# Query-major score pass regrouped into 64-query blocks: ten causal units per batch instead of twelve, with the mask, the maxima and the shift rows re-laid to match

A Trainium2 kernel in raw Bass, reviewed for correctness before it was run.

## The reference

~~~python
import numpy as np
import jax
import jax.numpy as jnp
def _softmax(x, axis=-1):
    return jax.nn.softmax(x, axis=axis)
def _gelu(x):
    return jax.nn.gelu(x, approximate=True)
def _silu(x):
    return jax.nn.silu(x)
def _sigmoid(x):
    return jax.nn.sigmoid(x)
def _layernorm(x, axis=-1, eps=1e-05):
    m = jnp.mean(x, axis=axis, keepdims=True)
    v = jnp.var(x, axis=axis, keepdims=True)
    return (x - m) / jnp.sqrt(v + eps)
def _scatter_add(tgt, idx, src, axis=0):
    return tgt.at[idx].add(src)
def _segment_sum(src, seg, n):
    return jax.ops.segment_sum(src, seg, n)
kernel_name = 'mk_sandwich_d1_jaxref_r8_51b853'
def setup_inputs(seed: int=0):
    np.random.seed(seed)
    _w = jnp.asarray
    def _L0_attn_setup():
        import jax, jax.numpy as jnp
        import numpy as np
        import math
        D_MODEL = 128
        NUM_HEADS = 16
        D_HEAD = D_MODEL // NUM_HEADS
        BATCH = 4
        SEQ = 256
        def _trunc_normal(key, shape, sd):
            return sd * jax.random.truncated_normal(key, -3.0, 3.0, shape, dtype=jnp.float32)
        key = jax.random.key(seed)
        kx, kq, kk, kv, ko = jax.random.split(key, 5)
        sd = (2.0 / (NUM_HEADS * D_HEAD + D_MODEL)) ** 0.5
        x = jax.random.normal(kx, (BATCH, SEQ, D_MODEL), dtype=jnp.float32)
        WQ = _trunc_normal(kq, (NUM_HEADS, D_HEAD, D_MODEL), sd)
        WK = _trunc_normal(kk, (NUM_HEADS, D_HEAD, D_MODEL), sd)
        WV = _trunc_normal(kv, (NUM_HEADS, D_HEAD, D_MODEL), sd)
        WO = _trunc_normal(ko, (NUM_HEADS, D_MODEL, D_HEAD), sd)
        return {'x': x, 'WQ': WQ, 'WK': WK, 'WV': WV, 'WO': WO}
    _L0_attn_in = _L0_attn_setup()
    def _L0_ffn_setup():
        import jax, jax.numpy as jnp
        import numpy as np
        E, D, F = (8, 128, 512)
        B, S = (4, 256)
        def _layernorm(x, g, b, eps=1e-05):
            mu = jnp.mean(x, axis=-1, keepdims=True)
            var = jnp.var(x, axis=-1, keepdims=True)
            return (x - mu) * jax.lax.rsqrt(var + eps) * g + b
        key = jax.random.key(seed)
        ks = jax.random.split(key, 5)
        return {'input_features': jax.random.normal(ks[0], (B, S, D), jnp.float32), 'centroids': jax.random.normal(ks[1], (E, D), jnp.float32) * 0.1, 'ln_g': jnp.ones((E, D), jnp.float32), 'ln_b': jnp.zeros((E, D), jnp.float32), 'w1': jax.random.normal(ks[2], (E, F, D), jnp.float32) * (1.0 / np.sqrt(D).astype(np.float32)), 'b1': jnp.zeros((E, F), jnp.float32), 'w2': jax.random.normal(ks[3], (E, D, F), jnp.float32) * (1.0 / np.sqrt(F).astype(np.float32)), 'b2': jnp.zeros((E, D), jnp.float32)}
    _L0_ffn_in = _L0_ffn_setup()
    _d = {'L0_attn_x': _L0_attn_in['x'], 'L0_attn_WQ': _L0_attn_in['WQ'], 'L0_attn_WK': _L0_attn_in['WK'], 'L0_attn_WV': _L0_attn_in['WV'], 'L0_attn_WO': _L0_attn_in['WO'], 'L0_ffn_centroids': _L0_ffn_in['centroids'], 'L0_ffn_ln_g': _L0_ffn_in['ln_g'], 'L0_ffn_ln_b': _L0_ffn_in['ln_b'], 'L0_ffn_w1': _L0_ffn_in['w1'], 'L0_ffn_b1': _L0_ffn_in['b1'], 'L0_ffn_w2': _L0_ffn_in['w2'], 'L0_ffn_b2': _L0_ffn_in['b2']}
    _x0 = _d['L0_attn_x']
    _d['L0_attn_x'] = jax.random.normal(jax.random.fold_in(jax.random.key(seed), 1), (16, 256, 128), dtype=_x0.dtype)
    del _x0
    return _d
def reference(L0_attn_x, L0_attn_WQ, L0_attn_WK, L0_attn_WV, L0_attn_WO, L0_ffn_centroids, L0_ffn_ln_g, L0_ffn_ln_b, L0_ffn_w1, L0_ffn_b1, L0_ffn_w2, L0_ffn_b2):
    def _L0_attn_ref(x, WQ, WK, WV, WO):
        import jax, jax.numpy as jnp
        import numpy as np
        import math
        D_MODEL = 128
        NUM_HEADS = 16
        D_HEAD = D_MODEL // NUM_HEADS
        BATCH = 4
        SEQ = 256
        def _trunc_normal(key, shape, sd):
            return sd * jax.random.truncated_normal(key, -3.0, 3.0, shape, dtype=jnp.float32)
        Q = jnp.einsum('bsd,hkd->bhsk', x, WQ)
        K = jnp.einsum('bsd,hkd->bhsk', x, WK)
        V = jnp.einsum('bsd,hkd->bhsk', x, WV)
        d_k = Q.shape[-1]
        scores = jnp.einsum('bhqd,bhkd->bhqk', Q, K) / math.sqrt(d_k)
        seq_len = x.shape[-2]
        causal = jnp.tril(jnp.ones((seq_len, seq_len), dtype=bool))
        scores = jnp.where(causal, scores, -jnp.inf)
        probs = jax.nn.softmax(scores, axis=-1)
        attn = jnp.einsum('bhqk,bhkv->bhqv', probs, V)
        return jnp.einsum('bhsv,hdv->bsd', attn, WO)
    def _L0_ffn_ref(input_features, centroids, ln_g, ln_b, w1, b1, w2, b2):
        import jax, jax.numpy as jnp
        import numpy as np
        E, D, F = (8, 128, 512)
        B, S = (4, 256)
        def _layernorm(x, g, b, eps=1e-05):
            mu = jnp.mean(x, axis=-1, keepdims=True)
            var = jnp.var(x, axis=-1, keepdims=True)
            return (x - mu) * jax.lax.rsqrt(var + eps) * g + b
        Bf, Sf, Df = input_features.shape
        x = input_features.reshape(-1, Df)
        aff = x @ centroids.T
        assign = jnp.argmax(aff, axis=1)
        order = jnp.argsort(assign)
        xs = x[order]
        es = assign[order]
        alpha = jax.nn.sigmoid(jnp.take_along_axis(aff[order], es[:, None], axis=1))
        nE = centroids.shape[0]
        y = jnp.zeros_like(xs)
        for e in range(nE):
            h = _layernorm(xs, ln_g[e], ln_b[e])
            h = jax.nn.relu(h @ w1[e].T + b1[e])
            ye = xs + h @ w2[e].T + b2[e]
            y = y + jnp.where((es == e)[:, None], ye, 0.0)
        out_sorted = alpha * y + (1.0 - alpha) * xs
        inv = jnp.argsort(order)
        return out_sorted[inv].reshape(Bf, Sf, Df)
    x = L0_attn_x
    x = x + _layernorm(_L0_attn_ref(_layernorm(x, axis=-1), L0_attn_WQ, L0_attn_WK, L0_attn_WV, L0_attn_WO), axis=-1)
    x = x + _layernorm(_L0_ffn_ref(_layernorm(x, axis=-1), L0_ffn_centroids, L0_ffn_ln_g, L0_ffn_ln_b, L0_ffn_w1, L0_ffn_b1, L0_ffn_w2, L0_ffn_b2), axis=-1)
    return x
_drawn_inputs = setup_inputs
def setup_inputs(seed=0):
    import zlib
    import numpy as np
    out = dict(_drawn_inputs(seed))
    spreads = {'L0_ffn_ln_g': (1.0, 0.2),
     'L0_ffn_ln_b': (0.0, 0.368),
     'L0_ffn_b1': (0.0, 0.375),
     'L0_ffn_b2': (0.0, 0.271)}
    factors = {}
    for name, (base, spread) in spreads.items():
        noise = np.random.default_rng([zlib.crc32(name.encode()), seed]).standard_normal(out[name].shape)
        drawn = base * np.exp(spread * noise) if base else spread * noise
        out[name] = jnp.asarray(drawn.astype(out[name].dtype))
    for name, factor in factors.items():
        out[name] = (out[name] * factor).astype(out[name].dtype)
    return out
~~~

## The kernel before

This version passed the check below.

Parts that the change does not touch are left out, as marked.

~~~python
from contextlib import ExitStack
import numpy as np
import concourse.bass as bass
from concourse import mybir
ALU = mybir.AluOpType
ACT = mybir.ActivationFunctionType
AX_X = mybir.AxisListType.X
F32 = mybir.dt.float32
BF16 = mybir.dt.bfloat16
I32 = mybir.dt.int32
U32 = mybir.dt.uint32
P = 128
EPS = 1e-5
NEG = -1e30
class Nth:
    def __init__(self, k):
        self.k = k
    def plus(self, n):
        return Nth(self.k + n)
    def times(self, a, b=0):
        return a * self.k + b
    def turns(self, ring, a, b=0):
# ... lines 23 to 30 left out
def sandwich_kernel(nc, x, attn_w, w1x, w2t, b2, cent_t, out):
    B, SEQ, D = x.shape
    NH = 16
    DH = D // NH
    E = w1x.shape[0]
    F = w2t.shape[1] // E
    NT = B * SEQ // P
    FC = F // P
    FX = F + 2 + FC
    assert w1x.shape[2] == FX
    NG = NH // 4
    SCALE = float(DH) ** -0.5
    ST = NT + E - 1
    TOK, GATE, EPSV, BIAS, RSTD, GAIN = range(D, D + 6)
    ROW = D + 6
    CAP = (NT + 1) * P
    BASE = P * P
    assert (E - 1) * (NT + 1) + NT - P <= 2 * P
    assert D == P and SEQ == 2 * P and B % 2 == 0
    RING = 3
    UB, XR, OR, WR, ZR = 3, 14, 4, 4, 4
    LEAD = 4
    NPAIR = 6
    SHIFT = P - 2
    xs_dram = nc.dram_tensor("xs_rows", (E * CAP + P, ROW), F32, kind="Internal").ap()
    qk_dram = nc.dram_tensor("qk_parts", (RING, 2, 3, DH, NH, SEQ), BF16, kind="Internal").ap()
    with ExitStack() as ctx:
        def sb(name, shape, dt=F32):
            return ctx.enter_context(nc.sbuf_tensor(name, shape, dt))
        def ps(name, shape, dt=F32):
            return ctx.enter_context(nc.psum_tensor(name, shape, dt))
        def sem(name):
            return ctx.enter_context(nc.semaphore(name))
        wat = sb("wat", [P, 4, D])
        w1s = sb("w1s", [P, WR, FX])
        w2_tab = sb("w2_tab", [P, E * FC * D])
        b2_tab = sb("b2_tab", [P, E * D])
        cent = sb("cent", [P, E])
        ident = sb("ident", [P, P])
        identb = sb("identb", [P, P], BF16)
        causal = sb("causal", [P, 4, P], BF16)
        before = sb("before", [P, P])
        beforeb = sb("beforeb", [P, P], BF16)
        ones = sb("ones", [P, P])
        onesb = sb("onesb", [P, P], BF16)
        mhalf = sb("mhalf", [P, NT])
        x_all = sb("x_all", [P, NT, D])
        pay = sb("pay", [P, RING, 2, ROW])
        fill = sb("fill", [P, ROW])
        fill_at = sb("fill_at", [P, 1], I32)
        mvx = sb("mvx", [P, NT, 2])
        vex = sb("vex", [P, NT])
        rsx = sb("rsx", [P, NT])
        nbx = sb("nbx", [P, NT])
        stx = sb("stx", [P, NT, 6])
        xn = sb("xn", [P, RING, 2, D])
        xnT = sb("xnT", [P, RING, SEQ])
        qkp = sb("qkp", [P, RING, 6, SEQ], BF16)
        res1 = sb("res1", [P, 2, SEQ])
        aug = sb("aug", [P, 2 * RING * NH * SEQ], BF16)
        augv = aug[:, :].rearrange("p (s r h t) -> p s r h t", s=2, r=RING, h=NH)
        qaug, kaug = augv[:, 0], augv[:, 1]
        nmf = sb("nmf", [P, RING, NH, 2])
        nmp = sb("nmp", [P, RING, 2, 2, 16], BF16)
        nmT = sb("nmT", [32, RING, 2, P], BF16)
        vaug = sb("vaug", [P, RING, 2, NH, 32])
        p0 = sb("p0", [P, 2, 4, SEQ])
        p1 = sb("p1", [P, 2, 4, P])
        oT = sb("oT", [P, 4, SEQ])
        rden = sb("rden", [P, 2, NH])
        on = sb("on", [P, 2, NH, DH])
        onT = sb("onT", [P, SEQ])
        yb = sb("yb", [P, RING, 2, D])
        st_ln = sb("st_ln", [P, 2, 2, 6])
        mv_y = sb("mv_y", [P, 2, 2])
# ... lines 106 to 142 left out
        def carve(table, *shapes):
# ... lines 144 to 146 left out
            for shape in shapes:
# ... lines 148 to 154 left out
                at += n
            return views
        (xs,) = carve(x_all, (XR, ROW))
        nh, nT, hs, zb, zf, zn, zo = carve(vaug, (2, D), (2, P), (2, FC, P), (2, D), (ZR, D), (2, D), (OR, D))
        stz = sb("stz", [P, 2, 6])
        mvz = sb("mvz", [P, ZR, 2])
        vez = sb("vez", [P, ZR])
        rsz = sb("rsz", [P, ZR])
        nbz = sb("nbz", [P, ZR])
        S = ps("S", [P, 2, 512])
        ST0 = ps("ST0", [P, 4, SEQ])
        ST1 = ps("ST1", [P, 4, P])
        O = ps("O", [P, 2, 2, SEQ])
        M = ps("M", [P, 512])
        names = ("w_attn w_cent w_ffn x_in x_next x_rest qzero kone ids_r consts pmem vmem vones "
                 "st_x agg_x ve_x rs_x nb_x xn_r xnT_r xnT_d qk_r hi_d r1_d mid_d parts_d "
                 "v_r v_d s_r red nm_hi nm_d shT_r sh_d st0_r st1_r exp0 exp1 sel0 sel1 pv o_ev "
                 "otr_r rden_d on_d onT_r onT_d y_r y_d "
                 "ln_st ln_ag ln_ve ln_rs x2_d fT_r wo_st wo_ag wo_d cm_r cm_d am_d fT_d ar_r ar_d id_in "
                 "ln_sh chosen ex_d al_p al_d run_d pw_d pf_d pos_d total_r tl ends_d rt pads "
                 "nh_d xsT_r nT_d h_r ha_d hd_d z_r zb_d zf_d st_z agg_z ve_z rs_z nb_z zn_d zo_d").split()
        s = {n: sem(n) for n in names}
        qk_w = [sem(f"qk_w{p}") for p in range(RING)]
        aug_in = [sem(f"aug_in{p}") for p in range(RING)]
        sh_in = [sem(f"sh_in{h}") for h in (0, 1)]
        FIRST_SCAT = (UB + 1 - 2) % RING
        scat = [sem(f"scat{p}") for p in range(RING)]
        w1_in = [sem(f"w1_in{p}") for p in range(WR)]
        xs_in = [sem(f"xs_in{p}") for p in range(XR)]
        out_s = [sem(f"out_s{p}") for p in range(OR)]
        STATS = [(0, 2), (2, 2 * RING), (2 * RING, 4 * RING), (4 * RING, NT // 2 + 2 * RING), (NT // 2 + 2 * RING, NT)]
        block = ctx.enter_context(nc.Block())
        LAST = B - 1
        def part(p, c):
            return qkp[:, p, c:6 - c:5 - 2 * c, :]
        NA = FC // 2
        def hidden(p, c):
            if c < NA:
                return S[:, p, c * P:(c + 1) * P]
            return ST0[:, 2 * p:2 * p + 2].rearrange("p a n -> p (a n)")[:, (c - NA) * P:(c - NA + 1) * P]
        def iterations(eng, step):
            for i in range(B + 4):
                step(Nth(i))
        def tiles(eng, step):
            for k in range(-3, ST + 5):
                step(Nth(k))
        def tile(t, stage):
            n = t.plus(stage)
            return n if 0 <= n.k < ST else None
        def column(t, n):
            return w1s[:, t.slot(WR), F + n:F + n + 1]
        def expert(eng, t):
            return eng.value_load(t.pick(eidx)[0:1], min_val=0, max_val=E - 1)
        def at(i, stage):
            b = i.plus(stage)
            return b if 0 <= b.k <= LAST else None
        def pad(eng, experts):
            for e in experts:
                end = eng.value_load(ends[0:1, e:e + 1], min_val=e * CAP, max_val=(e + 1) * CAP - P)
                eng.dma_start(xs_dram[bass.ds(end, P), :], fill[:, :]).then_inc(s["pads"], 16)
        @block.sync
        def _(sp):
# ... lines 217 to 221 left out
            def parts_out(b):
                p = b.slot(RING)
                sp.wait_ge(s["parts_d"], b.times(1, 1))
                if b.follows(RING):
                    sp.wait_ge(aug_in[p], b.turns(RING, 96))
                sp.dma_start(qk_dram[p].rearrange("s c d h t -> (d h) (s c) t"), qkp[:, p]).then_inc(qk_w[p], 16)
            def parts_in(b):
# ... lines 229 to 233 left out
                for n in (3, 2, 1):
                    rows = n * DH
                    sp.dma_start(qaug[row:row + rows, p], qk_dram[p, 0, 0:n].rearrange("c d h t -> (c d) h t"))\
                        .then_inc(aug_in[p], 16)
                    sp.dma_start(kaug[row:row + rows, p], qk_dram[p, 1, 3 - n:3].rearrange("c d h t -> (c d) h t"))\
                        .then_inc(aug_in[p], 16)
                    row += rows
            def shift(b, half):
                p = b.slot(RING)
                sp.wait_ge(s["sh_d"], b.times(2, half + 1))
                if b.follows(RING):
                    sp.wait_ge(s["st1_r"], b.times(NG, -NG * (RING - 1)))
                sp.dma_start(qaug[SHIFT:P, p, 8 * half:8 * half + 8].rearrange("c h (q t) -> c (h q) t", t=P),
                             nmT[:, p, half]).then_inc(sh_in[half], 16)
            parts_out(Nth(0))
            sp.wait_ge(s["qzero"], 1)
            sp.wait_ge(s["kone"], 1)
            parts_in(Nth(0))
            parts_out(Nth(1))
            sp.wait_ge(s["qzero"], 3)
            sp.wait_ge(s["kone"], 3)
            parts_in(Nth(1))
            shift(Nth(0), 0)
            def step(i):
                if b := at(i, 0):
                    shift(b, 1)
                if b := at(i, 2):
                    parts_out(b)
                if b := at(i, 2):
# ... lines 263 to 309 left out
        def _(pool):
            g = nc.gpsimd
            two_ones = float(np.array([0x3F803F80], np.uint32).view(np.float32)[0])
            g.memset(ident[:, :], 0.0).then_inc(s["pmem"], 1)
            g.memset(mhalf[:, :], -0.5).then_inc(s["consts"], 1)
            pool.wait_ge(s["pmem"], 1)
            g.affine_select(out=ident[:, :], in_=ident[:, :], compare_op=ALU.not_equal, fill=1.0, base=0,
                            pattern=[[-1, P]], channel_multiplier=1).then_inc(s["consts"], 1)
            def power_x(n):
                lo, hi = STATS[n]
                pool.wait_ge(s["ve_x"], n + 1)
                g.tensor_tensor(rsx[:, lo:hi], vex[:, lo:hi], mhalf[:, lo:hi], op=ALU.pow).then_inc(s["rs_x"], 1)
            pool.wait_ge(s["consts"], 2)
            power_x(0)
            power_x(1)
            g.memset(kaug[:, 0].bitcast(F32), two_ones).then_inc(s["kone"], 1)
            def low(b):
                p = b.slot(RING)
                pool.wait_ge(s["mid_d"], b.times(1, 1))
                if b.follows(RING):
                    pool.wait_ge(qk_w[p], b.turns(RING, 16))
                g.tensor_tensor(part(p, 2), res1[:, :, :], part(p, 1), op=ALU.subtract).then_inc(s["parts_d"], 1)
            def select(i, gr):
                v = p0[:, gr % 2, :, 0:P]
                pool.wait_ge(s["exp0"], i.times(NG, gr + 1))
                g.affine_select(out=v, in_=v, compare_op=ALU.is_ge, fill=0.0, base=0,
                                pattern=[[0, 4], [1, P]], channel_multiplier=-1).then_inc(s["sel0"], 1)
                pool.wait_ge(s["exp1"], i.times(NG, gr + 1))
                v = p1[:, gr % 2]
                g.affine_select(out=v, in_=v, compare_op=ALU.is_ge, fill=0.0, base=0,
                                pattern=[[0, 4], [1, P]], channel_multiplier=-1).then_inc(s["sel1"], 1)
            def power(b, n):
                pool.wait_ge(s["ln_ve"], b.times(2, n + 1))
# ... lines 343 to 349 left out
                pool.wait_ge(s["x2_d"], b.times(1, 1))
                g.tensor_copy(pay[:, b.slot(RING), :, TOK].bitcast(I32), b.pick(tokid, 2, 2)).then_inc(s["id_in"], 1)
            def scatter(b, t):
                p = b.slot(RING)
                if t == 0:
                    pool.wait_ge(s["ln_sh"], b.times(1, 1))
                    pool.wait_ge(s["id_in"], b.times(1, 1))
                    pool.wait_ge(s["al_d"], b.times(1, 1))
                    pool.wait_ge(s["pos_d"], b.times(1, 1))
                g.indirect_dma_start(out=xs_dram, out_offset=bass.IndirectOffsetOnAxis(ap=pos[:, p, t:t + 1].bitcast(U32), axis=0),
                                     in_=pay[:, p, t, :], in_offset=None).then_inc(scat[p], 16)
            low(Nth(0))
            g.memset(causal[:, :, :], 0.0).then_inc(s["pmem"], 1)
            g.memset(before[:, :], 1.0).then_inc(s["pmem"], 1)
            g.memset(ones[:, :], 1.0).then_inc(s["consts"], 1)
            g.tensor_copy(identb[:, :], ident[:, :]).then_inc(s["consts"], 1)
            pool.wait_ge(s["pmem"], 3)
            g.affine_select(out=causal[:, :, :], in_=causal[:, :, :], compare_op=ALU.is_ge, fill=NEG, base=0,
                            pattern=[[0, 4], [-1, P]], channel_multiplier=1).then_inc(s["consts"], 1)
            g.affine_select(out=before[:, :], in_=before[:, :], compare_op=ALU.is_gt, fill=0.0, base=0,
                            pattern=[[1, P]], channel_multiplier=-1).then_inc(s["consts"], 1)
            g.memset(kaug[:, 1].bitcast(F32), two_ones).then_inc(s["kone"], 1)
            g.memset(kaug[:, 2].bitcast(F32), two_ones).then_inc(s["kone"], 1)
            low(Nth(1))
            power_x(2)
            g.iota(tokid[:, :], [[P, NT]], base=0, channel_multiplier=1).then_inc(s["ids_r"], 1)
            g.memset(fill[:, :], 0.0).then_inc(s["ids_r"], 1)
            g.iota(fill_at[:, :], [[0, 1]], base=E * CAP, channel_multiplier=1).then_inc(s["ids_r"], 1)
            for table, by, base in ((down, -1, E), (steps, P, 0), (slots, 1, 0), (starts, CAP, -BASE), (run0, CAP // P, -P)):
                g.iota(table[:, :], [[by, table.shape[-1]]], base=base, channel_multiplier=0,
                       allow_small_or_imprecise_dtypes=True).then_inc(s["consts"], 1)
            pool.wait_ge(s["consts"], 11)
            for table, by in ((run[:, 0], run0), (beforeb, before), (onesb, ones)):
                g.tensor_copy(table[:, :], by[:, :]).then_inc(s["consts"], 1)
            pool.wait_ge(s["ids_r"], 3)
            g.iota(fill[:, TOK:TOK + 1].bitcast(I32), [[0, 1]], base=NT * P, channel_multiplier=1).then_inc(s["ids_r"], 1)
            g.memset(fill[:, EPSV:EPSV + 1], 1.0).then_inc(s["ids_r"], 1)
            pool.wait_ge(s["ids_r"], 5)
            g.indirect_dma_start(out=xs_dram, out_offset=bass.IndirectOffsetOnAxis(ap=fill_at[:, 0:1].bitcast(U32), axis=0),
                                 in_=fill[:, :], in_offset=None).then_inc(scat[FIRST_SCAT], 16)
            low(Nth(2))
            def step(i):
# ... lines 392 to 434 left out
        def _(act):
            a = nc.scalar
            def xnT_out(b):
                p = b.slot(RING)
                act.wait_ge(s["xnT_r"], b.times(1, 1))
                if b.follows(RING):
                    act.wait_ge(s["v_r"], b.times(1, 1 - RING))
                a.activation(xnT[:, p], M[:, 0:SEQ], ACT.Copy).then_inc(s["xnT_d"], 1)
            def high(b):
                p = b.slot(RING)
                act.wait_ge(s["qk_r"], b.times(1, 1))
                if b.follows(RING):
                    act.wait_ge(qk_w[p], b.turns(RING, 16))
                a.activation(part(p, 0), M[:, :].rearrange("p (s t) -> p s t", s=2), ACT.Copy).then_inc(s["hi_d"], 1)
            def middle(b):
                p = b.slot(RING)
                act.wait_ge(s["r1_d"], b.times(1, 1))
                a.activation(part(p, 1), res1[:, :, :], ACT.Copy).then_inc(s["mid_d"], 1)
            def shift_out(b, half):
                act.wait_ge(s["shT_r"], b.times(2, half + 1))
                if b.follows(RING):
                    act.wait_ge(sh_in[half], b.times(16, 16 * (1 - RING)))
                p = b.slot(RING)
                a.activation(nmT[:, p, half], M[:, 0:P // 2].bitcast(BF16)[0:32, 0:P], ACT.Copy).then_inc(s["sh_d"], 1)
            def v_out(b):
                p = b.slot(RING)
# ... lines 461 to 472 left out
            def exp_far(i, gr):
                act.wait_ge(s["st1_r"], i.times(NG, gr + 1))
                a.activation(p1[:, gr % 2], ST1[:, :, :], ACT.Exp, scale=SCALE).then_inc(s["exp1"], 1)
            def o_out(i, half):
                act.wait_ge(s["pv"], i.times(NG, 2 * half + 2))
                if i.follows(1):
                    act.wait_ge(s["otr_r"], i.times(2))
                a.activation(oT[:, 2 * half:2 * half + 2], O[:, half], ACT.Copy).then_inc(s["o_ev"], 1)
            def onT_out(i):
                act.wait_ge(s["onT_r"], i.times(1, 1))
                if i.follows(1):
                    act.wait_ge(s["y_r"], i.times(1))
                a.activation(onT[:, :], M[:, 0:SEQ], ACT.Copy).then_inc(s["onT_d"], 1)
            def y_out(i):
                act.wait_ge(s["y_r"], i.times(1, 1))
                if i.follows(RING):
                    act.wait_ge(s["x2_d"], i.times(1, 1 - RING))
                a.activation(yb[:, i.slot(RING)], M[:, 0:SEQ].rearrange("p (t d) -> p t d", t=2), ACT.Copy).then_inc(s["y_d"], 1)
            def fT_out(i):
                act.wait_ge(s["fT_r"], i.times(1, 1))
                if i.follows(1):
                    act.wait_ge(s["ar_r"], i.times(1))
                a.activation(fT[:, :, :], M[:, 0:SEQ].rearrange("p (t n) -> p t n", t=2), ACT.Copy).then_inc(s["fT_d"], 1)
            def affinities_and_ranks_out(n, ln, last):
                act.wait_ge(s["ar_r"], n.times(1, 1))
# ... lines 498 to 505 left out
            def normalise_x(b):
                n = next(n for n, (lo, hi) in enumerate(STATS) if lo <= 2 * b.k < hi)
                act.wait_ge(s["nb_x"], n - 1)
                act.wait_ge(s["xnT_r"], b.times(1, 1 - RING))
                for t in (0, 1):
                    src = b.pick(x_all, 1, 2, t).rearrange("p o d -> p (o d)")
                    last = a.activation(xn[:, b.slot(RING), t], src, ACT.Identity, scale=b.pick(rsx, 1, 2, t),
                                        bias=b.pick(nbx, 1, 2, t))
                last.then_inc(s["xn_r"], 1)
            for n in (0, 1):
                xnT_out(Nth(n))
# ... lines 517 to 613 left out
        def _(pe):
# ... lines 615 to 619 left out
            def transpose_x(b):
                take_m()
                pe.wait_ge(s["xn_r"], b.times(1, 1))
                for t in (0, 1):
                    last = nc.tensor.transpose(M[:, t * P:(t + 1) * P], xn[:, b.slot(RING), t], ident[:, :])
                last.then_inc(s["xnT_r"], 1)
                m_free[0] = [("xnT_d", b.times(1, 1))]
            def project_qk(b):
                take_m()
                pe.wait_ge(s["xnT_d"], b.times(1, 1))
                for w in (0, 1):
                    last = mm(M[:, w * SEQ:(w + 1) * SEQ], wat[:, w], xnT[:, b.slot(RING)], start=True, stop=True)
                last.then_inc(s["qk_r"], 1)
                m_free[0] = [("hi_d", b.times(1, 1)), ("r1_d", b.times(1, 1))]
            def project_v(b):
                take_m()
                for t in (0, 1):
                    last = mm(M[:, t * P:(t + 1) * P], xnT[:, b.slot(RING), t * P:(t + 1) * P], wat[:, 2],
                              start=True, stop=True)
                last.then_inc(s["v_r"], 1)
                m_free[0] = [("v_d", b.times(1, 1))]
            def transpose_shift(b, half):
                take_m()
                pe.wait_ge(s["nm_d"], b.times(2, half + 1))
                nc.tensor.transpose(M[:, 0:P // 2].bitcast(BF16)[0:32, 0:P],
                                    nmp[:, b.slot(RING), half].rearrange("p c r -> p (c r)"), identb[:, :]).then_inc(s["shT_r"], 1)
                m_free[0] = [("sh_d", b.times(2, half + 1))]
            def scores_by_query(b, gr, u):
                p = b.slot(RING)
                n = 3 * gr + u
                if n == 0:
                    pe.wait_ge(aug_in[p], b.turns(RING, 96, 96))
                if b.k > 0 or n >= 2:
                    pe.wait_ge(s["red"], b.times(12, n - 1))
                bank = S[:, n % 2]
                q, k = qaug[0:SHIFT, p], kaug[0:SHIFT, p]
                if u == 0:
                    mm(bank, identb[:, :], causal[:, :, :], start=True, stop=False)
                    for j in range(4):
                        h = 4 * gr + j
                        last = mm(bank[:, j * P:(j + 1) * P], q[:, h, 0:P], k[:, h, 0:P], start=False, stop=(j == 3))
                else:
                    mm(bank.rearrange("p (j c n) -> p j c n", j=2, c=2)[:, :, 1], identb[:, :], causal[:, 0:2],
                       start=True, stop=False)
                    for j in range(2):
                        h = 4 * gr + 2 * (u - 1) + j
                        for kb in (0, 1):
                            last = mm(bank[:, j * SEQ + kb * P:j * SEQ + (kb + 1) * P], q[:, h, P:SEQ],
                                      k[:, h, kb * P:(kb + 1) * P], start=False, stop=(j == 1 and kb == 1))
                last.then_inc(s["s_r"], 1)
            def scores_near(i, gr):
                p = i.slot(RING)
                if gr % 2 == 0:
                    pe.wait_ge(sh_in[gr // 2], i.times(16, 16))
                if i.k > 0 or gr > 0:
                    pe.wait_ge(s["exp0"], i.times(NG, gr))
                for j in range(4):
                    h = 4 * gr + j
                    last = mm(ST0[:, j], kaug[:, p, h, 0:P], qaug[:, p, h], start=True, stop=True)
                last.then_inc(s["st0_r"], 1)
            def scores_far(i, gr):
                p = i.slot(RING)
# ... lines 682 to 731 left out
            def centroid_sums():
                take_m()
                pe.wait_ge(s["w_cent"], 16)
                mm(M[:, 0:E], ones[:, :], cent[:, :], start=True, stop=True).then_inc(s["cm_r"], 1)
                m_free[0] = [("cm_d", 1)]
            def affinities_and_ranks(n, ln, last):
# ... lines 738 to 742 left out
                if last:
                    pe.wait_ge(s["run_d"], last.times(2, 2))
                    rank_m = M[:, 2 * E:4 * E].rearrange("p (t e) -> p t e", e=E)
                    mm(rank_m, beforeb[:, :], last.pick(hot, 2, 2), start=True, stop=False)
                    ins = mm(rank_m, onesb[:, :], last.pick(run, 2, 2), start=False, stop=True)
                ins.then_inc(s["ar_r"], 1)
                m_free[0] = [("ar_d", n.times(1, 1))]
            pe.wait_ge(s["consts"], 2)
            pe.wait_ge(s["w_attn"], 16)
            for n in (0, 1):
                transpose_x(Nth(n))
                project_qk(Nth(n))
                if n == 0:
                    project_v(Nth(n))
            transpose_x(Nth(2))
            pe.wait_ge(s["consts"], 6)
            for gr in range(NG):
                for u in range(3):
                    scores_by_query(Nth(0), gr, u)
                if gr == 1:
                    transpose_shift(Nth(0), 0)
                if gr == 2:
                    project_qk(Nth(2))
            def step(i):
                t, new, nxt, old, l2, ln, last = (at(i, n) for n in (0, 3, 1, -1, -2, -3, -4))
                for gr in range(NG):
                    if t:
                        scores_near(t, gr)
                    if nxt:
                        scores_by_query(nxt, gr, 0)
                    if gr == 0 and l2:
                        project_o(l2)
                    if gr == 1 and old:
# ... lines 776 to 807 left out
            take_m()
            mm(M[:, 0:E], onesb[:, :], run[:, NT], start=True, stop=True).then_inc(s["total_r"], 1)
            pe.wait_ge(s["rt"], 1)
            pe.wait_ge(s["w_ffn"], 16 * (E + 1))
# ... lines 812 to 818 left out
            def up(t):
# ... lines 820 to 822 left out
                for c in range(FC):
                    if t.follows(2) and c in (0, NA):
                        pe.wait_ge(s["hd_d" if c else "ha_d"], t.times(1, -1))
                    last = mm(hidden(p, c), w1s[:, t.slot(WR), c * P:(c + 1) * P], nT[:, p], start=True, stop=True)
                    if c in (NA - 1, FC - 1):
# ... lines 828 to 850 left out
        def _(dve):
            v = nc.vector
            def x_stats(n, k=None):
                lo, hi = STATS[n]
                if k is not None:
                    lo, hi = lo + k, min(lo + k + 1, hi)
                for t in range(lo, hi):
                    ins = v.bn_stats(stx[:, t], x_all[:, t])
                    if t == STATS[n][1] - 1:
                        ins.then_inc(s["st_x"], 1)
            def x_variance(n):
                lo, hi = STATS[n]
                dve.wait_ge(s["st_x"], n + 1)
                for t in range(lo, hi):
                    last = v.bn_aggr(mvx[:, t], stx[:, t])
                last.then_inc(s["agg_x"], 1)
                dve.wait_ge(s["agg_x"], n + 1)
                v.tensor_scalar_add(vex[:, lo:hi], mvx[:, lo:hi, 1], EPS).then_inc(s["ve_x"], 1)
            v.memset(qaug[:, 0].bitcast(F32), 0.0).then_inc(s["qzero"], 1)
            dve.wait_ge(s["x_in"], 16)
            x_stats(0)
            x_variance(0)
            def x_bias(n):
                lo, hi = STATS[n]
                dve.wait_ge(s["rs_x"], n + 1)
                v.scalar_tensor_tensor(out=nbx[:, lo:hi], in0=mvx[:, lo:hi, 0], scalar=-1.0, in1=rsx[:, lo:hi],
                                       op0=ALU.mult, op1=ALU.mult).then_inc(s["nb_x"], 1)
            def normalise_x(b):
                p = b.slot(RING)
                for t in (0, 1):
                    src = b.pick(x_all, 1, 2, t).rearrange("p o d -> p (o d)")
                    last = v.tensor_scalar(xn[:, p, t], src, b.pick(mvx, 1, 2, t)[:, :, 0], b.pick(rsx, 1, 2, t),
                                           ALU.subtract, ALU.mult)
                last.then_inc(s["xn_r"], 1)
            def residue(b):
                dve.wait_ge(s["hi_d"], b.times(1, 1))
                if b.follows(1):
                    dve.wait_ge(s["parts_d"], b.times(1))
                v.tensor_tensor(res1[:, :, :], M[:, :].rearrange("p (s t) -> p s t", s=2), part(b.slot(RING), 0),
                                ALU.subtract).then_inc(s["r1_d"], 1)
            def maxima(b, gr, u):
                p = b.slot(RING)
                n = 3 * gr + u
                dve.wait_ge(s["s_r"], b.times(12, n + 1))
                if u == 0:
                    dst, k = nmf[:, p, 4 * gr:4 * gr + 4, 0], 4
                else:
                    dst, k = nmf[:, p, 4 * gr + 2 * (u - 1):4 * gr + 2 * u, 1], 2
                v.tensor_reduce(dst, S[:, n % 2].rearrange("p (j n) -> p j n", j=k), op=ALU.max, axis=AX_X,
                                negate=True).then_inc(s["red"], 1)
            def maxima_and_stats(i, b, gr, u):
                maxima(b, gr, u)
                if i.k < 2:
                    x_stats(i.k + 3, 3 * gr + u)
            def shift_parts(b, half):
                p = b.slot(RING)
                src = nmf[:, p, 8 * half:8 * half + 8].rearrange("p h q -> p (h q)")
                dve.wait_ge(s["red"], b.times(12, 6 * half + 6))
                if b.follows(RING):
                    dve.wait_ge(s["shT_r"], b.times(2, half + 1 - 2 * RING))
                v.tensor_copy(nmp[:, p, half, 0], src).then_inc(s["nm_hi"], 1)
                dve.wait_ge(s["nm_hi"], b.times(2, half + 1))
                v.tensor_tensor(nmp[:, p, half, 1], src, nmp[:, p, half, 0], ALU.subtract).then_inc(s["nm_d"], 1)
            def divide(i, qb):
                mo = M[:, :].rearrange("p (h n) -> p h n", n=32)
                dve.wait_ge(s["otr_r"], i.times(2, qb + 1))
                v.reciprocal(rden[:, qb], mo[:, :, DH]).then_inc(s["rden_d"], 1)
                dve.wait_ge(s["rden_d"], i.times(2, qb + 1))
                if i.follows(1):
                    dve.wait_ge(s["onT_r"], i.times(1))
                v.tensor_tensor(on[:, qb], mo[:, :, 0:DH], rden[:, qb].unsqueeze(2).to_broadcast([P, NH, DH]),
                                ALU.mult).then_inc(s["on_d"], 1)
            def centre_wo(n):
# ... lines 924 to 973 left out
            def choose(b, n):
                if n == 0:
                    dve.wait_ge(s["ar_d"], b.times(1, 1))
                    v.tensor_reduce(b.pick(amax, 2, 2), b.pick(aff, 2, 2), op=ALU.max, axis=AX_X).then_inc(s["chosen"], 1)
                    return
                dve.wait_ge(s["chosen"], b.times(4, n))
# ... lines 980 to 990 left out
                last.then_inc(s["chosen"], 1)
            def count(b, t):
                if t == 0:
                    dve.wait_ge(s["chosen"], b.times(4, 4))
# ... lines 995 to 1017 left out
            def place(b, n):
# ... lines 1019 to 1022 left out
                if n == 1:
                    dve.wait_ge(s["pw_d"], b.times(1, 1))
                    v.tensor_reduce(b.pick(posf, 2, 2), b.pick(posw, 2, 2), op=ALU.add, axis=AX_X).then_inc(s["pf_d"], 1)
                if n == 2:
                    dve.wait_ge(s["pf_d"], b.times(1, 1))
                    v.tensor_scalar(pos[:, b.slot(RING)], b.pick(posf, 2, 2), float(BASE), None, ALU.add).then_inc(s["pos_d"], 1)
            dve.wait_ge(s["rs_x"], 1)
            normalise_x(Nth(0))
            dve.wait_ge(s["x_next"], 16)
            x_stats(1)
            x_variance(1)
            v.memset(vaug[:, 0], 0.0).then_inc(s["vmem"], 1)
            dve.wait_ge(s["vmem"], 1)
            v.memset(vaug[:, 0, :, :, DH:DH + 1], 1.0).then_inc(s["vones"], 1)
            dve.wait_ge(s["rs_x"], 2)
            normalise_x(Nth(1))
            residue(Nth(0))
            v.memset(qaug[:, 1].bitcast(F32), 0.0).then_inc(s["qzero"], 1)
            v.memset(qaug[:, 2].bitcast(F32), 0.0).then_inc(s["qzero"], 1)
            residue(Nth(1))
            normalise_x(Nth(2))
            dve.wait_ge(s["x_rest"], 16)
            x_stats(2)
            x_variance(2)
            v.memset(vaug[:, 1], 0.0)
            v.memset(vaug[:, 2], 0.0).then_inc(s["vmem"], 1)
            dve.wait_ge(s["vmem"], 2)
            v.memset(vaug[:, 1, :, :, DH:DH + 1], 1.0).then_inc(s["vones"], 1)
            v.memset(vaug[:, 2, :, :, DH:DH + 1], 1.0).then_inc(s["vones"], 1)
            for gr in range(NG):
                for u in range(3):
                    maxima(Nth(0), gr, u)
                if gr % 2:
                    shift_parts(Nth(0), gr // 2)
                if gr == 2:
                    residue(Nth(2))
            x_bias(2)
            def step(i):
                new, nxt, old = at(i, 3), at(i, 1), at(i, -1)
                l2, l3, l4 = at(i, -2), at(i, -3), at(i, -4)
                if nxt:
                    maxima_and_stats(i, nxt, 0, 0)
                if nxt:
# ... lines 1066 to 1079 left out
                    maxima_and_stats(i, nxt, 1, 1)
                if l2:
                    ln_variance(l2, 0)
                if l4:
                    alphas(l4, 0)
                if old:
                    divide(old, 1)
                if l4:
                    alphas(l4, 1)
                if nxt:
                    maxima_and_stats(i, nxt, 1, 2)
                if nxt:
                    maxima_and_stats(i, nxt, 2, 0)
                    shift_parts(nxt, 0)
                if l2:
                    add_y(l2)
                if nxt:
                    maxima_and_stats(i, nxt, 2, 1)
                if l2:
                    ln_stats(l2, 1)
                if l4:
                    place(l4, 0)
                if i.k == 1:
                    centre_centroids()
                if l3:
                    choose(l3, 0)
# ... lines 1106 to 1233 left out
def kernel(L0_attn_x, L0_attn_WQ, L0_attn_WK, L0_attn_WV, L0_attn_WO, L0_ffn_centroids, L0_ffn_ln_g, L0_ffn_ln_b,
# ... lines 1235 to 1250 left out
    for name, value in arrays.items():
        value = np.ascontiguousarray(value)
        ins[f"in_{name}"] = value
        args[name] = nc.dram_tensor(f"in_{name}", value.shape, mybir.dt.from_np(value.dtype), kind="ExternalInput").ap()
    out = nc.dram_tensor("out_x", tuple(L0_attn_x.shape), F32, kind="ExternalOutput").ap()
# ... lines 1256 to 1258 left out
~~~

## The change

The pass that finds each query's maximum score used to compute whole 128-query blocks, including keys that the causal mask discards. The change splits queries into quarters of 64 and puts two heads side by side on the two partition halves of a PSUM bank. Each quarter then multiplies only the keys it can see, so a batch takes ten full-bank units instead of twelve. The mask becomes one 64-wide triangle repeated on both halves and added last, and the negated maxima return to the query operand's shift rows with one DMA per partition half.

~~~diff
--- before.py
+++ after.py
@@ -46,8 +46,10 @@
     CAP = (NT + 1) * P
     BASE = P * P
     assert (E - 1) * (NT + 1) + NT - P <= 2 * P
     assert D == P and SEQ == 2 * P and B % 2 == 0
+    QB = P // 2
+    UNITS = 10
     RING = 3
     UB, XR, OR, WR, ZR = 3, 14, 4, 4, 4
     LEAD = 4
     NPAIR = 6
@@ -67,9 +69,10 @@
         b2_tab = sb("b2_tab", [P, E * D])
         cent = sb("cent", [P, E])
         ident = sb("ident", [P, P])
         identb = sb("identb", [P, P], BF16)
-        causal = sb("causal", [P, 4, P], BF16)
+        causal = sb("causal", [P, 4, QB], BF16)
+        triangle = sb("triangle", [P, P], BF16)
         before = sb("before", [P, P])
         beforeb = sb("beforeb", [P, P], BF16)
         ones = sb("ones", [P, P])
         onesb = sb("onesb", [P, P], BF16)
@@ -89,9 +92,9 @@
         res1 = sb("res1", [P, 2, SEQ])
         aug = sb("aug", [P, 2 * RING * NH * SEQ], BF16)
         augv = aug[:, :].rearrange("p (s r h t) -> p s r h t", s=2, r=RING, h=NH)
         qaug, kaug = augv[:, 0], augv[:, 1]
-        nmf = sb("nmf", [P, RING, NH, 2])
+        nmf = sb("nmf", [P, RING, 2, 4, 4])
         nmp = sb("nmp", [P, RING, 2, 2, 16], BF16)
         nmT = sb("nmT", [32, RING, 2, P], BF16)
         vaug = sb("vaug", [P, RING, 2, NH, 32])
         p0 = sb("p0", [P, 2, 4, SEQ])
@@ -166,9 +169,9 @@
         ST1 = ps("ST1", [P, 4, P])
         O = ps("O", [P, 2, 2, SEQ])
         M = ps("M", [P, 512])
         names = ("w_attn w_cent w_ffn x_in x_next x_rest qzero kone ids_r consts pmem vmem vones "
-                 "st_x agg_x ve_x rs_x nb_x xn_r xnT_r xnT_d qk_r hi_d r1_d mid_d parts_d "
+                 "mask_d st_x agg_x ve_x rs_x nb_x xn_r xnT_r xnT_d qk_r hi_d r1_d mid_d parts_d "
                  "v_r v_d s_r red nm_hi nm_d shT_r sh_d st0_r st1_r exp0 exp1 sel0 sel1 pv o_ev "
                  "otr_r rden_d on_d onT_r onT_d y_r y_d "
                  "ln_st ln_ag ln_ve ln_rs x2_d fT_r wo_st wo_ag wo_d cm_r cm_d am_d fT_d ar_r ar_d id_in "
                  "ln_sh chosen ex_d al_p al_d run_d pw_d pf_d pos_d total_r tl ends_d rt pads "
@@ -191,8 +194,12 @@
         def hidden(p, c):
             if c < NA:
                 return S[:, p, c * P:(c + 1) * P]
             return ST0[:, 2 * p:2 * p + 2].rearrange("p a n -> p (a n)")[:, (c - NA) * P:(c - NA + 1) * P]
+        def unit(gr, u):
+            return 5 * (gr // 2) + 3 * (gr % 2) + u
+        def units(gr):
+            return 2 if gr % 2 else 3
         def iterations(eng, step):
             for i in range(B + 4):
                 step(Nth(i))
         def tiles(eng, step):
@@ -242,10 +249,12 @@
                 p = b.slot(RING)
                 sp.wait_ge(s["sh_d"], b.times(2, half + 1))
                 if b.follows(RING):
                     sp.wait_ge(s["st1_r"], b.times(NG, -NG * (RING - 1)))
-                sp.dma_start(qaug[SHIFT:P, p, 8 * half:8 * half + 8].rearrange("c h (q t) -> c (h q) t", t=P),
-                             nmT[:, p, half]).then_inc(sh_in[half], 16)
+                for h in (0, 1):
+                    at = 8 * half + 4 * h
+                    sp.dma_start(qaug[SHIFT:P, p, at:at + 4].rearrange("c h (j t) -> c (h j) t", t=QB),
+                                 nmT[:, p, half, QB * h:QB * h + QB]).then_inc(sh_in[half], 16)
             parts_out(Nth(0))
             sp.wait_ge(s["qzero"], 1)
             sp.wait_ge(s["kone"], 1)
             parts_in(Nth(0))
@@ -358,15 +367,15 @@
                     pool.wait_ge(s["pos_d"], b.times(1, 1))
                 g.indirect_dma_start(out=xs_dram, out_offset=bass.IndirectOffsetOnAxis(ap=pos[:, p, t:t + 1].bitcast(U32), axis=0),
                                      in_=pay[:, p, t, :], in_offset=None).then_inc(scat[p], 16)
             low(Nth(0))
-            g.memset(causal[:, :, :], 0.0).then_inc(s["pmem"], 1)
+            g.memset(triangle[:, :], 0.0).then_inc(s["pmem"], 1)
             g.memset(before[:, :], 1.0).then_inc(s["pmem"], 1)
             g.memset(ones[:, :], 1.0).then_inc(s["consts"], 1)
             g.tensor_copy(identb[:, :], ident[:, :]).then_inc(s["consts"], 1)
             pool.wait_ge(s["pmem"], 3)
-            g.affine_select(out=causal[:, :, :], in_=causal[:, :, :], compare_op=ALU.is_ge, fill=NEG, base=0,
-                            pattern=[[0, 4], [-1, P]], channel_multiplier=1).then_inc(s["consts"], 1)
+            g.affine_select(out=triangle[:, :], in_=triangle[:, :], compare_op=ALU.is_ge, fill=NEG, base=0,
+                            pattern=[[-1, P]], channel_multiplier=1).then_inc(s["consts"], 1)
             g.affine_select(out=before[:, :], in_=before[:, :], compare_op=ALU.is_gt, fill=0.0, base=0,
                             pattern=[[1, P]], channel_multiplier=-1).then_inc(s["consts"], 1)
             g.memset(kaug[:, 1].bitcast(F32), two_ones).then_inc(s["kone"], 1)
             g.memset(kaug[:, 2].bitcast(F32), two_ones).then_inc(s["kone"], 1)
@@ -644,30 +653,38 @@
                 nc.tensor.transpose(M[:, 0:P // 2].bitcast(BF16)[0:32, 0:P],
                                     nmp[:, b.slot(RING), half].rearrange("p c r -> p (c r)"), identb[:, :]).then_inc(s["shT_r"], 1)
                 m_free[0] = [("sh_d", b.times(2, half + 1))]
             def scores_by_query(b, gr, u):
-                p = b.slot(RING)
-                n = 3 * gr + u
+                if u >= units(gr):
+                    return
+                p, n = b.slot(RING), unit(gr, u)
+                half, kind = n // 5, n % 5
                 if n == 0:
                     pe.wait_ge(aug_in[p], b.turns(RING, 96, 96))
                 if b.k > 0 or n >= 2:
-                    pe.wait_ge(s["red"], b.times(12, n - 1))
+                    pe.wait_ge(s["red"], b.times(UNITS, n - 1))
                 bank = S[:, n % 2]
                 q, k = qaug[0:SHIFT, p], kaug[0:SHIFT, p]
-                if u == 0:
-                    mm(bank, identb[:, :], causal[:, :, :], start=True, stop=False)
-                    for j in range(4):
-                        h = 4 * gr + j
-                        last = mm(bank[:, j * P:(j + 1) * P], q[:, h, 0:P], k[:, h, 0:P], start=False, stop=(j == 3))
+                def score(pair, quarter, col):
+                    keys = QB * (quarter + 1)
+                    for h in (0, 1):
+                        head = 8 * half + 4 * h + pair
+                        mm(bank[QB * h:QB * h + QB, col:col + keys], q[:, head, QB * quarter:QB * quarter + QB],
+                           k[:, head, 0:keys], start=(col == 0), stop=False)
+                if kind < 2:
+                    for r in (0, 1):
+                        score(2 * kind + r, 3, 2 * P * r)
+                    masked, blocks = bank.rearrange("p (r n) -> p r n", r=2)[:, :, 3 * QB:4 * QB], 2
+                elif kind == 2:
+                    for r in range(4):
+                        score(r, 1, P * r)
+                    masked, blocks = bank.rearrange("p (r n) -> p r n", r=4)[:, :, QB:P], 4
                 else:
-                    mm(bank.rearrange("p (j c n) -> p j c n", j=2, c=2)[:, :, 1], identb[:, :], causal[:, 0:2],
-                       start=True, stop=False)
-                    for j in range(2):
-                        h = 4 * gr + 2 * (u - 1) + j
-                        for kb in (0, 1):
-                            last = mm(bank[:, j * SEQ + kb * P:j * SEQ + (kb + 1) * P], q[:, h, P:SEQ],
-                                      k[:, h, kb * P:(kb + 1) * P], start=False, stop=(j == 1 and kb == 1))
-                last.then_inc(s["s_r"], 1)
+                    for r in (0, 1):
+                        score(2 * (kind - 3) + r, 2, 2 * P * r)
+                        score(2 * (kind - 3) + r, 0, 2 * P * r + 3 * QB)
+                    masked, blocks = bank.rearrange("p (r n) -> p r n", r=2)[:, :, 2 * QB:4 * QB], 4
+                mm(masked, identb[:, :], causal[:, 0:blocks], start=False, stop=True).then_inc(s["s_r"], 1)
             def scores_near(i, gr):
                 p = i.slot(RING)
                 if gr % 2 == 0:
                     pe.wait_ge(sh_in[gr // 2], i.times(16, 16))
@@ -755,10 +772,11 @@
                 if n == 0:
                     project_v(Nth(n))
             transpose_x(Nth(2))
             pe.wait_ge(s["consts"], 6)
+            pe.wait_ge(s["mask_d"], 2)
             for gr in range(NG):
-                for u in range(3):
+                for u in range(units(gr)):
                     scores_by_query(Nth(0), gr, u)
                 if gr == 1:
                     transpose_shift(Nth(0), 0)
                 if gr == 2:
@@ -888,25 +906,34 @@
                     dve.wait_ge(s["parts_d"], b.times(1))
                 v.tensor_tensor(res1[:, :, :], M[:, :].rearrange("p (s t) -> p s t", s=2), part(b.slot(RING), 0),
                                 ALU.subtract).then_inc(s["r1_d"], 1)
             def maxima(b, gr, u):
-                p = b.slot(RING)
-                n = 3 * gr + u
-                dve.wait_ge(s["s_r"], b.times(12, n + 1))
-                if u == 0:
-                    dst, k = nmf[:, p, 4 * gr:4 * gr + 4, 0], 4
+                if u >= units(gr):
+                    return
+                p, n = b.slot(RING), unit(gr, u)
+                half, kind = n // 5, n % 5
+                dve.wait_ge(s["s_r"], b.times(UNITS, n + 1))
+                def most(quarter, first, count, src):
+                    return v.tensor_reduce(nmf[:, p, half, first:first + count, quarter], src, op=ALU.max, axis=AX_X,
+                                           negate=True)
+                if kind == 2:
+                    last = most(1, 0, 4, S[:, n % 2].rearrange("p (r n) -> p r n", r=4))
                 else:
-                    dst, k = nmf[:, p, 4 * gr + 2 * (u - 1):4 * gr + 2 * u, 1], 2
-                v.tensor_reduce(dst, S[:, n % 2].rearrange("p (j n) -> p j n", j=k), op=ALU.max, axis=AX_X,
-                                negate=True).then_inc(s["red"], 1)
+                    two = S[:, n % 2].rearrange("p (r n) -> p r n", r=2)
+                    if kind < 2:
+                        last = most(3, 2 * kind, 2, two)
+                    else:
+                        most(2, 2 * (kind - 3), 2, two[:, :, 0:3 * QB])
+                        last = most(0, 2 * (kind - 3), 2, two[:, :, 3 * QB:4 * QB])
+                last.then_inc(s["red"], 1)
             def maxima_and_stats(i, b, gr, u):
                 maxima(b, gr, u)
-                if i.k < 2:
-                    x_stats(i.k + 3, 3 * gr + u)
+                if i.k < 2 and u < units(gr):
+                    x_stats(i.k + 3, unit(gr, u))
             def shift_parts(b, half):
                 p = b.slot(RING)
-                src = nmf[:, p, 8 * half:8 * half + 8].rearrange("p h q -> p (h q)")
-                dve.wait_ge(s["red"], b.times(12, 6 * half + 6))
+                src = nmf[:, p, half].rearrange("p r j -> p (r j)")
+                dve.wait_ge(s["red"], b.times(UNITS, 5 * half + 5))
                 if b.follows(RING):
                     dve.wait_ge(s["shT_r"], b.times(2, half + 1 - 2 * RING))
                 v.tensor_copy(nmp[:, p, half, 0], src).then_inc(s["nm_hi"], 1)
                 dve.wait_ge(s["nm_hi"], b.times(2, half + 1))
@@ -1036,8 +1063,12 @@
             v.memset(vaug[:, 0, :, :, DH:DH + 1], 1.0).then_inc(s["vones"], 1)
             dve.wait_ge(s["rs_x"], 2)
             normalise_x(Nth(1))
             residue(Nth(0))
+            dve.wait_ge(s["consts"], 5)
+            for low_q in (0, QB):
+                v.tensor_copy(causal[low_q:low_q + QB], triangle[low_q:low_q + QB, low_q:low_q + QB].unsqueeze(1)
+                              .to_broadcast([QB, 4, QB])).then_inc(s["mask_d"], 1)
             v.memset(qaug[:, 1].bitcast(F32), 0.0).then_inc(s["qzero"], 1)
             v.memset(qaug[:, 2].bitcast(F32), 0.0).then_inc(s["qzero"], 1)
             residue(Nth(1))
             normalise_x(Nth(2))
@@ -1049,9 +1080,9 @@
             dve.wait_ge(s["vmem"], 2)
             v.memset(vaug[:, 1, :, :, DH:DH + 1], 1.0).then_inc(s["vones"], 1)
             v.memset(vaug[:, 2, :, :, DH:DH + 1], 1.0).then_inc(s["vones"], 1)
             for gr in range(NG):
-                for u in range(3):
+                for u in range(units(gr)):
                     maxima(Nth(0), gr, u)
                 if gr % 2:
                     shift_parts(Nth(0), gr // 2)
                 if gr == 2:
@@ -1088,10 +1119,10 @@
                     alphas(l4, 1)
                 if nxt:
                     maxima_and_stats(i, nxt, 1, 2)
                 if nxt:
+                    shift_parts(nxt, 0)
                     maxima_and_stats(i, nxt, 2, 0)
-                    shift_parts(nxt, 0)
                 if l2:
                     add_y(l2)
                 if nxt:
                     maxima_and_stats(i, nxt, 2, 1)
~~~

## The check

The check is the build for the chip, then a run in the instruction-level simulator with its race detector on. The run must end, and the outputs must be finite and agree with the reference within bounds. The ways it can end:

A. it passes
B. a data race: two accesses to the same memory (SBUF, PSUM or DRAM) that nothing orders, a PSUM bank conflict among them
C. a semaphore race: a wait that different increments can meet, or an increment or clear that is not ordered with a wait and can change what the wait sees
D. deadlock or hang: instructions wait on each other for ever, whether the build finds the cycle, the simulator stops, or the run times out
E. NaN or inf turns up in an output or on the way
F. wrong values: finite, but they differ from the reference by more than the check allows
G. a read of memory that was never written or still holds another tile's data, or an access out of bounds
H. the build refuses the kernel: no space, an operand or instruction that the hardware rules do not allow, or a check of the builder such as low-precision accumulation
I. the chip stops the program with an error

## The review, before the run

**Unit arithmetic.** `unit(gr, u)` gives 0-2, 3-4, 5-7, 8-9, so there are ten units. Ten is even, so `n % 2` keeps alternating banks across batches. Unit n waits for `red` at 10b+n-1, which is exactly unit n-2 drained. At n=0 that is 10b-1, unit 8 of the batch before. `shift_parts` waits for 10b+5 or 10b+10 after units 4 and 9. Safe.

**PSUM bits.** `start=(col == 0)` fires once per partition half. By the Trainium skill's PSUM page it clears the bank only in the quadrants written, so the h=1 start leaves h=0 alone. Later columns find clear bits and overwrite. The mask matmul then adds onto set bits. Kinds 0/1 fill 2×256 columns, kind 2 fills 4×128, and kinds 3/4 fill 2×(192+64). All 512 columns and 128 partitions are written before DVE reads. Safe.

**Mask.** The masked views select keys 192-255, 64-127, and 128-191 plus 0-63, each a diagonal block. `triangle[low_q:..., low_q:...]` is the right block on either half. DVE waits for `consts` 5, the triangle select. PE waits for `mask_d` 2. The last DVE step that Pool needs to reach count 5 is `residue(Nth(0))`, and DVE issues that earlier, so there is no cycle.

**Maxima layout.** `nmf[:, p, half, pair, quarter]` is fully written. The transpose gives row c·16+pair·4+quarter and column 64h+t. The destination `c (h j) t` from head 8·half+4h matches it. The local name `at` shadows the helper only inside `shift`. `x_stats` needs ten slots (12 to 22 and 22 to 32) and gets k=0..9.

**Shift DMAs: least trusted.** `shift` now issues two DMAs per batch and half, each ending in `.then_inc(sh_in[half], 16)`. The semaphore therefore rises by 32 per batch. Neither consumer was rescaled:

- PE in `scores_near`: `pe.wait_ge(sh_in[gr // 2], i.times(16, 16))`
- ACT in `shift_out`: `act.wait_ge(sh_in[half], b.times(16, 16 * (1 - RING)))`

At i=0 PE waits for 16 while both DMAs may be in flight. Either one's completion, or a mixture of their engines' increments, meets the wait. The Trainium skill's DMA page warns of exactly this: with two DMAs sharing one semaphore, an intermediate count does not say whose bytes landed.

Group 0 reads heads 0-3, written by the h=0 DMA. Group 1 reads heads 4-7, written by the h=1 DMA, and has no wait of its own because of `gr % 2 == 0`. Full ordering needs 32.

From i=1 the wait is weaker still. It asks for 32, which batch 0 alone supplies. In general 32i ≥ 16i+16 once i ≥ 1, so PE can read `qaug[SHIFT:P]` before batch i's shift has landed. The old count also serialised one batch's shift after the previous batch's, and that is lost.

ACT has the same error. At b=3 it waits for 16, where batch 0's two DMAs add 32, before overwriting `nmT`.

`aug_in` shows the sound form: six DMAs share a semaphore and the wait is for all 96.

**What the checker reports.** Values may well survive, since the DMAs may land in time and softmax tolerates a missing shift, so F is unlikely to come first. The ambiguous wait precedes the matmuls that read the rows, so a semaphore report is likelier than a data race on `qaug`, though the same miscount creates both. The repair is `i.times(32, 32)` in PE and `b.times(32, 32 * (1 - RING))` in ACT.

**Build.** Outputs of 64 partitions starting at 0 or 64 are legal column tiles. Moving widths are at most 256 columns. The DMA's element counts agree (2·16·64 = 32·64).

Chances: A 3%, B 30%, C 59%, D 2%, E 1%, F 2%, G 1%, H 2%, I 0%.

Forecast: C

## The result

The version failed with a semaphore race.

~~~text
SemaphoreRace: PE (I-4189) waits for semaphore $202 sh_in0 >= 16, which can be met by SP (I-79) (incremented it to 16) and also by SP (I-80) (incremented it to 32): on hardware the wait may pass after either.
~~~

## The repair

A later version passed the same check. Against the failing version:

~~~diff
--- before.py
+++ after.py
@@ -456,19 +456,19 @@
                     act.wait_ge(qk_w[p], b.turns(RING, 16))
                 a.activation(part(p, 0), M[:, :].rearrange("p (s t) -> p s t", s=2), ACT.Copy).then_inc(s["hi_d"], 1)
             def middle(b):
                 p = b.slot(RING)
                 act.wait_ge(s["r1_d"], b.times(1, 1))
                 a.activation(part(p, 1), res1[:, :, :], ACT.Copy).then_inc(s["mid_d"], 1)
             def shift_out(b, half):
                 act.wait_ge(s["shT_r"], b.times(2, half + 1))
                 if b.follows(RING):
-                    act.wait_ge(sh_in[half], b.times(16, 16 * (1 - RING)))
+                    act.wait_ge(sh_in[half], b.times(32, 32 * (1 - RING)))
                 p = b.slot(RING)
                 a.activation(nmT[:, p, half], M[:, 0:P // 2].bitcast(BF16)[0:32, 0:P], ACT.Copy).then_inc(s["sh_d"], 1)
             def v_out(b):
                 p = b.slot(RING)
                 act.wait_ge(s["v_r"], b.times(1, 1))
                 if b.follows(RING):
                     act.wait_ge(s["pv"], b.times(NG, NG * (1 - RING)))
                 else:
                     act.wait_ge(s["vones"], p + 1)
@@ -681,19 +681,19 @@
                 else:
                     for r in (0, 1):
                         score(2 * (kind - 3) + r, 2, 2 * P * r)
                         score(2 * (kind - 3) + r, 0, 2 * P * r + 3 * QB)
                     masked, blocks = bank.rearrange("p (r n) -> p r n", r=2)[:, :, 2 * QB:4 * QB], 4
                 mm(masked, identb[:, :], causal[:, 0:blocks], start=False, stop=True).then_inc(s["s_r"], 1)
             def scores_near(i, gr):
                 p = i.slot(RING)
                 if gr % 2 == 0:
-                    pe.wait_ge(sh_in[gr // 2], i.times(16, 16))
+                    pe.wait_ge(sh_in[gr // 2], i.times(32, 32))
                 if i.k > 0 or gr > 0:
                     pe.wait_ge(s["exp0"], i.times(NG, gr))
                 for j in range(4):
                     h = 4 * gr + j
                     last = mm(ST0[:, j], kaug[:, p, h, 0:P], qaug[:, p, h], start=True, stop=True)
                 last.then_inc(s["st0_r"], 1)
             def scores_far(i, gr):
                 p = i.slot(RING)
                 if i.k > 0 or gr > 0:
~~~

## Which parts matter

Each of these was run through the same check:

- only the part of the repair at lines 465 to 465 (from `act.wait_ge(sh_in[half], b.times(16, 16 * (1 - RING)))`) of the failing version: failed with a semaphore race, as before
- only the part of the repair at lines 690 to 690 (from `pe.wait_ge(sh_in[gr // 2], i.times(16, 16))`) of the failing version: passed the check

## Why

**The fault.** `shift` used to issue one DMA per batch and half. It now loops `for h in (0, 1):` and each DMA ends in `.then_inc(sh_in[half], 16)`, so `sh_in[half]` rises by 32 per batch. The matmul side kept the old scale: `pe.wait_ge(sh_in[gr // 2], i.times(16, 16))`.

**How the message arises.** `sh_in0` is waited on by PE in `scores_near` only when `gr` is 0, and `i.times(16, 16)` equals 16 only at i = 0. The waiter is therefore the wait before the first near-score matmuls of batch 0.

The first two increments of `sh_in0` come from `shift(Nth(0), 0)`, one per trip of the `h` loop. They match SP (I-79), to 16, and SP (I-80), to 32. SP issues them back to back with no wait between, so PE can pass 16 after one DMA or after both.

Full ordering needs 32. The h = 0 DMA writes the shift rows of heads 0-3 and the h = 1 DMA those of heads 4-7. Group 1 reads heads 4-7 without a `sh_in` wait of its own, because of `if gr % 2 == 0:`.

Later trips are no better. At i = 1 PE asks for 32, which batch 0 alone supplies. The message names the wait at i = 0 alone, so the later ones are arithmetic, not tool output.

**What the repair does.** The line `pe.wait_ge(sh_in[gr // 2], i.times(32, 32))` asks for 32(i + 1), the whole contribution of batches 0 to i. With this line alone the check passed.

It is a cure, not a silencing. The next batch cannot add early to that count. Its half-0 transpose waits for `nm_d`, which needs `red` from units 0-4. Unit 3 is issued on PE after `scores_near(t, 0)` has waited. For half 1, unit 8 is issued after `scores_near(t, 2)` has waited on `sh_in[1]`.

**The ACT line.** `act.wait_ge(sh_in[half], b.times(32, 32 * (1 - RING)))` corrects the same stale scale. Alone it failed as before, and without it the check passed, so it has no part in removing this error.

The same chain explains why the stale ACT wait does no harm once PE is right. `shift_out(b, half)` first waits for `shT_r` at 2b + half + 1. PE sends that transpose only after passing `sh_in[half]` ≥ 32b, which covers batches 0 to b - 1. ACT needs only batch b - 3, so its own wait at 16(b - 2) is already met. In the failing version PE passed only 16b, so this cover was not sound there. The rescaled line asks for the total that batches 0 to b - 3 add; that this total means those batches have landed still rests on PE's chain, which keeps later batches from adding early.

**Not settled.** No run shows which bytes would be stale, or whether output values would move. The other changed areas (bits, mask, maxima layout, DMA row order) are backed by PE's one-line repair passing the whole check.

## On a chip

Yes, it could do harm: the Trainium skill's DMA page reports stale words read on trn2 when two in-flight DMAs share one semaphore and the wait is for less than both, and here PE could read `qaug[SHIFT:P]` before the rows land. A shift that is uniformly stale for a query would mostly cancel in the softmax, but one that lands part-way through that query's key blocks, or one so far off that an exponent overflows or underflows, would not; this effect on values is inferred from the code and was not run.

## The review in hindsight

The forecast and the cause were right. The deciding step was the count: "The semaphore therefore rises by 32 per batch. Neither consumer was rescaled", followed by "At i=0 PE waits for 16 while both DMAs may be in flight". That is the wait and the pair of increments the tool named.

The statement "ACT has the same error" holds for the failing version, and both lines are in the later repair, but the review did not ask what else orders ACT. `shift_out` starts with `act.wait_ge(s["shT_r"], b.times(2, half + 1))`, and PE reaches that transpose only after its own `sh_in` wait of the batch before. With PE's wait rescaled, ACT is therefore covered, and the run with PE's line alone passed. The two lines should have been ranked: PE as the fault, ACT as a leftover that leans on PE.

The 30% for a data race was a fair hedge, since the same miscount leaves the reads of `qaug` unordered.

## What to carry to other kernels

When one DMA is split into several that increment the same semaphore, find every wait on that semaphore on every engine and rescale both its factor and its offset. A wait for part of the sum does not say which transfer has landed when the transfers are in flight together, so then wait for the full total, or give each transfer its own semaphore, and in either case check that no later transfer can add to the count before the counted ones have landed. Then check which of the stale waits is the only ordering and which is already implied by another engine's chain: here one line decided the check and the other did not.
